# Software-pipelined decoder layer: turn schedule reordered, output norm deferred by one turn with a double-buffered accumulator, steps split, projection banks exchanged

A Trainium2 kernel in raw Bass, reviewed for correctness before it was run.

## The reference

~~~python
import numpy as np
import jax
import jax.numpy as jnp
def _softmax(x, axis=-1):
    return jax.nn.softmax(x, axis=axis)
def _gelu(x):
    return jax.nn.gelu(x, approximate=True)
def _silu(x):
    return jax.nn.silu(x)
def _sigmoid(x):
    return jax.nn.sigmoid(x)
def _layernorm(x, axis=-1, eps=1e-05):
    m = jnp.mean(x, axis=axis, keepdims=True)
    v = jnp.var(x, axis=axis, keepdims=True)
    return (x - m) / jnp.sqrt(v + eps)
def _scatter_add(tgt, idx, src, axis=0):
    return tgt.at[idx].add(src)
def _segment_sum(src, seg, n):
    return jax.ops.segment_sum(src, seg, n)
kernel_name = 'mk_decoder_postln_d1_seqx_r8_25d5a0'
def setup_inputs(seed: int=0):
    np.random.seed(seed)
    _w = jnp.asarray
    def _rec_inputs():
        import jax
        import jax.numpy as jnp
        _rk = jax.random.key(seed)
        x = 7.22e-05 + 1 * jax.random.normal(jax.random.fold_in(_rk, 1), (32, 128, 128), jnp.float32)
        _lenS = 128 - jax.random.randint(jax.random.fold_in(_rk, 7), (32,), 0, max(1, 128 // 4) + 1, jnp.int32)
        _lenS2 = 128 - jax.random.randint(jax.random.fold_in(_rk, 8), (32,), 0, max(1, 128 // 4) + 1, jnp.int32)
        _ctx_1024P = jax.random.normal(jax.random.fold_in(_rk, 11), (32, 16, 128), jnp.float32)
        _ctx_1024c = jax.random.dirichlet(jax.random.fold_in(_rk, 511), 0.3 * jnp.ones((16,), jnp.float32), (32, 128))
        _ctx_1024t = jnp.einsum('bsk,bkd->bsd', _ctx_1024c, _ctx_1024P)
        _ctx_1024t = _ctx_1024t * jax.lax.rsqrt(jnp.mean(jnp.square(_ctx_1024t)) + 1e-12) * 0.953939
        ctx_1024 = 4.13588e-05 + 0.999923 * (_ctx_1024t + 0.3 * jax.random.normal(jax.random.fold_in(_rk, 611), (32, 128, 128), jnp.float32))
        return (x, ctx_1024)
    x, ctx_1024 = _rec_inputs()
    def _L0_attn_setup():
        import jax, jax.numpy as jnp
        import numpy as np
        NUM_LANDMARKS = 64
        key = jax.random.key(seed)
        ks = jax.random.split(key, 4)
        B, S, D = (4, 512, 128)
        init = 0.02
        return {'hidden_states': jax.random.normal(ks[0], (B, S, D), dtype=jnp.float32), 'Wq': jax.random.normal(ks[1], (D, D), dtype=jnp.float32) * init, 'bq': jnp.zeros((D,), dtype=jnp.float32), 'Wk': jax.random.normal(ks[2], (D, D), dtype=jnp.float32) * init, 'bk': jnp.zeros((D,), dtype=jnp.float32), 'Wv': jax.random.normal(ks[3], (D, D), dtype=jnp.float32) * init, 'bv': jnp.zeros((D,), dtype=jnp.float32)}
    _L0_attn_all = _L0_attn_setup()
    _L0_attn_in = {k: v for k, v in _L0_attn_all.items() if k in ('Wq', 'bq', 'Wk', 'bk', 'Wv', 'bv')}
    del _L0_attn_all
    def _L0_xattn_setup():
        import jax, jax.numpy as jnp
        import numpy as np
        D_MODEL = 128
        N_HEADS = 16
        HEAD_DIM = D_MODEL // N_HEADS
        key = jax.random.key(seed)
        ks = jax.random.split(key, 6)
        B, S = (4, 256)
        query = jax.random.normal(ks[0], (B, S, D_MODEL), dtype=jnp.float32)
        key_value = jax.random.normal(ks[1], (B, S, D_MODEL), dtype=jnp.float32)
        scale = 1.0 / np.sqrt(D_MODEL)
        Wq = jax.random.normal(ks[2], (D_MODEL, D_MODEL), dtype=jnp.float32) * scale
        Wk = jax.random.normal(ks[3], (D_MODEL, D_MODEL), dtype=jnp.float32) * scale
        Wv = jax.random.normal(ks[4], (D_MODEL, D_MODEL), dtype=jnp.float32) * scale
        Wo = jax.random.normal(ks[5], (D_MODEL, D_MODEL), dtype=jnp.float32) * scale
        return {'query': query, 'key_value': key_value, 'Wq': Wq, 'Wk': Wk, 'Wv': Wv, 'Wo': Wo}
    _L0_xattn_all = _L0_xattn_setup()
    _L0_xattn_in = {k: v for k, v in _L0_xattn_all.items() if k in ('Wq', 'Wk', 'Wv', 'Wo')}
    del _L0_xattn_all
    def _L0_ffn_setup():
        import jax, jax.numpy as jnp
        import numpy as np
        B, S, D, H, O, E, K = (4, 256, 128, 256, 128, 8, 2)
        key = jax.random.key(seed)
        ks = jax.random.split(key, 8)
        x = jax.random.normal(ks[0], (B, S, D), dtype=jnp.float32)
        gate_w = jax.random.uniform(ks[1], (E, D), dtype=jnp.float32, minval=-1, maxval=1) * np.sqrt(6.0 / D)
        gate_b = jnp.zeros((E,), dtype=jnp.float32)
        w1 = jax.random.uniform(ks[2], (E, D, H), dtype=jnp.float32, minval=-1, maxval=1) * np.sqrt(6.0 / D)
        b1 = jnp.zeros((E, H), dtype=jnp.float32)
        w2 = jax.random.uniform(ks[3], (E, H, O), dtype=jnp.float32, minval=-1, maxval=1) * np.sqrt(6.0 / H)
        b2 = jnp.zeros((E, O), dtype=jnp.float32)
        return {'x': x, 'gate_w': gate_w, 'gate_b': gate_b, 'w1': w1, 'b1': b1, 'w2': w2, 'b2': b2}
    _L0_ffn_all = _L0_ffn_setup()
    _L0_ffn_in = {k: v for k, v in _L0_ffn_all.items() if k in ('gate_w', 'gate_b', 'w1', 'b1', 'w2', 'b2')}
    del _L0_ffn_all
    return {'x': x, 'ctx_1024': ctx_1024, 'L0_attn_Wq': _L0_attn_in['Wq'], 'L0_attn_bq': _L0_attn_in['bq'], 'L0_attn_Wk': _L0_attn_in['Wk'], 'L0_attn_bk': _L0_attn_in['bk'], 'L0_attn_Wv': _L0_attn_in['Wv'], 'L0_attn_bv': _L0_attn_in['bv'], 'L0_xattn_Wq': _L0_xattn_in['Wq'], 'L0_xattn_Wk': _L0_xattn_in['Wk'], 'L0_xattn_Wv': _L0_xattn_in['Wv'], 'L0_xattn_Wo': _L0_xattn_in['Wo'], 'L0_ffn_gate_w': _L0_ffn_in['gate_w'], 'L0_ffn_gate_b': _L0_ffn_in['gate_b'], 'L0_ffn_w1': _L0_ffn_in['w1'], 'L0_ffn_b1': _L0_ffn_in['b1'], 'L0_ffn_w2': _L0_ffn_in['w2'], 'L0_ffn_b2': _L0_ffn_in['b2']}
def reference(x, ctx_1024, L0_attn_Wq, L0_attn_bq, L0_attn_Wk, L0_attn_bk, L0_attn_Wv, L0_attn_bv, L0_xattn_Wq, L0_xattn_Wk, L0_xattn_Wv, L0_xattn_Wo, L0_ffn_gate_w, L0_ffn_gate_b, L0_ffn_w1, L0_ffn_b1, L0_ffn_w2, L0_ffn_b2):
    import jax
    import jax.numpy as jnp
    def _L0_attn_ref(hidden_states, Wq, bq, Wk, bk, Wv, bv):
        import jax, jax.numpy as jnp
        import numpy as np
        NUM_LANDMARKS = 64
        B, S, D = hidden_states.shape
        L = NUM_LANDMARKS
        q = hidden_states @ Wq + bq
        k = hidden_states @ Wk + bk
        v = hidden_states @ Wv + bv
        q = jax.nn.softmax(q, axis=-1)
        k = jax.nn.softmax(k, axis=-1)
        k_landmarks = k.reshape(B, L, S // L, D).mean(axis=2)
        kernel_1 = jnp.einsum('bqd,bkd->bqk', q, k_landmarks)
        kernel_2 = jnp.einsum('bkd,bld->bkl', k_landmarks, k)
        kernel_3 = k * v
        mid = jnp.einsum('bkl,bld->bkd', kernel_2, kernel_3)
        output = jnp.einsum('bqk,bkd->bqd', kernel_1, mid)
        return output
    def _L0_xattn_ref(query, key_value, Wq, Wk, Wv, Wo):
        import jax, jax.numpy as jnp
        import numpy as np
        D_MODEL = 128
        N_HEADS = 16
        HEAD_DIM = D_MODEL // N_HEADS
        B, S, _ = query.shape
        H, Dh = (N_HEADS, HEAD_DIM)
        q = (query @ Wq.T).reshape(B, S, H, Dh).transpose(0, 2, 1, 3)
        k = (key_value @ Wk.T).reshape(B, S, H, Dh).transpose(0, 2, 1, 3)
        v = (key_value @ Wv.T).reshape(B, S, H, Dh).transpose(0, 2, 1, 3)
        scale = Dh ** (-0.5)
        scores = jnp.einsum('bhqd,bhkd->bhqk', q, k) * scale
        causal = jnp.tril(jnp.ones((S, S), dtype=bool))
        scores = jnp.where(causal, scores, -jnp.inf)
        attn = jax.nn.softmax(scores, axis=-1)
        out = jnp.einsum('bhqk,bhkd->bhqd', attn, v)
        out = out.transpose(0, 2, 1, 3).reshape(B, S, H * Dh)
        return out @ Wo.T
    def _L0_ffn_ref(x, gate_w, gate_b, w1, b1, w2, b2):
        import jax, jax.numpy as jnp
        import numpy as np
        B, S, D, H, O, E, K = (4, 256, 128, 256, 128, 8, 2)
        logits = jnp.einsum('bsd,ed->bse', x, gate_w) + gate_b
        probs = jax.nn.softmax(logits, axis=-1)
        topk_vals, topk_idx = jax.lax.top_k(probs, K)
        h = jax.nn.relu(jnp.einsum('bsd,edh->bseh', x, w1) + b1)
        expert_out = jnp.einsum('bseh,eho->bseo', h, w2) + b2
        sel = jnp.take_along_axis(expert_out, topk_idx[..., None], axis=2)
        return jnp.sum(sel * topk_vals[..., None], axis=2)
    x = _layernorm(x + _L0_attn_ref(x, L0_attn_Wq, L0_attn_bq, L0_attn_Wk, L0_attn_bk, L0_attn_Wv, L0_attn_bv), axis=-1)
    x = _layernorm(x + _L0_xattn_ref(x, ctx_1024, L0_xattn_Wq, L0_xattn_Wk, L0_xattn_Wv, L0_xattn_Wo), axis=-1)
    x = _layernorm(x + _L0_ffn_ref(x, L0_ffn_gate_w, L0_ffn_gate_b, L0_ffn_w1, L0_ffn_b1, L0_ffn_w2, L0_ffn_b2), axis=-1)
    return x
_drawn_inputs = setup_inputs
def setup_inputs(seed=0):
    import zlib
    import numpy as np
    out = dict(_drawn_inputs(seed))
    spreads = {'L0_attn_bq': (0.0, 2.0),
     'L0_attn_bk': (0.0, 2.0),
     'L0_attn_bv': (0.0, 0.8),
     'L0_ffn_gate_b': (0.0, 0.1),
     'L0_ffn_b1': (0.0, 0.1),
     'L0_ffn_b2': (0.0, 0.1)}
    factors = {'L0_attn_Wq': 25.324, 'L0_attn_Wk': 8.0, 'L0_attn_Wv': 8.0}
    for name, (base, spread) in spreads.items():
        noise = np.random.default_rng([zlib.crc32(name.encode()), seed]).standard_normal(out[name].shape)
        drawn = base * np.exp(spread * noise) if base else spread * noise
        out[name] = jnp.asarray(drawn.astype(out[name].dtype))
    for name, factor in factors.items():
        out[name] = (out[name] * factor).astype(out[name].dtype)
    return out
~~~

## The kernel before

This version passed the check below.

Parts that the change does not touch are left out, as marked.

~~~python
import concourse.bass as bass
from concourse import mybir
from contextlib import ExitStack
F32 = mybir.dt.float32
BF16 = mybir.dt.bfloat16
F32R = mybir.dt.float32r
ALU = mybir.AluOpType
ACT = mybir.ActivationFunctionType
AX = mybir.AxisListType.X
P = 128
EPS = 1e-5
MASKED = -1e30
LOWEST = -3e38
def decoder_layer(nc, x, x_t, ctx_t, w_qkv, b_qkv, xwq_t, xwk_t, xwv_t, xwo_t, gate_t, gate_b, w1, b1, w2, b2, out):
    NB, S, D = x.shape
    E, _, HID = w1.shape
    GB = 2
    T = GB * S
    NG = NB // GB
    NH, DH = 16, 8
    NJ = NH // 2
    QUADS = NH // 4
    UNITS = GB * QUADS
    LAG = 2
    SCALE = float(DH) ** -0.5
    NHB = HID // P
    K_OUT = 32
    Q_PART = [0, 0, 0, 1, 1, 2]
    K_PART = [0, 1, 2, 0, 1, 0]
    TERMS = len(Q_PART)
    PAIR = 2 * DH
    M_ROW = TERMS * PAIR
    NMR = NJ * GB
    N_FILLS = 9
    assert D == P and S == P and NHB == 2 and M_ROW + 6 <= P
    with ExitStack() as ctx:
        def sb(name, shape, dt=F32):
            return ctx.enter_context(nc.sbuf_tensor(name, shape, dt))
        def sem(name):
            return ctx.enter_context(nc.semaphore(name))
# ... lines 41 to 72 left out
        sum1 = sb("sum1", [P, GB, 2])
        rs1 = sb("rs1", [P, GB, 2])
        kn = sb("kn", [P, GB, D])
        mkkv = sb("mkkv", [P, GB, 2, D])
        eqT = sb("eqT", [P, T])
        gh = sb("gh", [P, GB, 2, D])
# ... lines 79 to 98 left out
        r2 = sb("r2", [P, GB, D])
        x2 = sb("x2", [P, GB, D])
        x2T = sb("x2T", [P, T])
        x2_hi = sb("x2_hi", [P, T], F32R)
# ... lines 103 to 107 left out
        chosen = sb("chosen", [P, GB, E])
        lsh = sb("lsh", [P, GB, E])
        eg = sb("eg", [P, GB, E])
        gsum = sb("gsum", [P, GB])
        grec = sb("grec", [P, GB])
        gmul = sb("gmul", [P, GB, E])
        gates = sb("gates", [P, GB, P])
        gT = sb("gT", [P, GB, S])
        hs = sb("hs", [P, 2, NHB, T])
        acc = sb("acc", [P, GB, D])
        o_s = sb("o_s", [P, GB, D])
        stats = [sb(f"stats{n}", [P, GB, 6]) for n in range(3)]
        mv = [sb(f"mv{n}", [P, GB, 2]) for n in range(3)]
        veps = [sb(f"veps{n}", [P, GB]) for n in range(3)]
        rstd = [sb(f"rstd{n}", [P, GB]) for n in range(3)]
        W = [ctx.enter_context(nc.psum_tensor(f"W{n}", [P, 512], F32)) for n in range(5)]
        HB = [ctx.enter_context(nc.psum_tensor(f"HB{n}", [P, 512], F32)) for n in range(2)]
        YB = ctx.enter_context(nc.psum_tensor("YB", [P, 512], F32))
        const_step, dve_set, consts_ready = sem("const_step"), sem("dve_set"), sem("consts_ready")
# ... lines 127 to 130 left out
        gateb_in_stores = sem("gateb_in_stores")
        qkv_ps, mk_ps, eqT_ps, gh_ps, r_ps, attn_ps = (sem(n) for n in ("qkv_ps", "mk_ps", "eqT_ps", "gh_ps", "r_ps", "attn_ps"))
        x1T_ps, kq_ps, v_ps = (sem(n) for n in ("x1T_ps", "kq_ps", "v_ps"))
        s_ps, mT_ps, st_ps, av_ps, oo_ps, onT_ps, y_ps = (sem(n) for n in ("s_ps", "mT_ps", "st_ps", "av_ps", "oo_ps", "onT_ps", "y_ps"))
# ... lines 135 to 142 left out
        rden_done, on_done, r2_done, x2_done, x2_lo_done = (sem(n) for n in ("rden_done", "on_done", "r2_done", "x2_done", "x2_lo_done"))
        lg_done, top_step, sum_step, gates_done, acc0_done = (sem(n) for n in ("lg_done", "top_step", "sum_step", "gates_done", "acc0_done"))
        acc_done, o_done = sem("acc_done"), sem("o_done")
        stats_done = [sem(f"stats{n}_done") for n in range(3)]
        mv_done = [sem(f"mv{n}_done") for n in range(3)]
        sel_done = sem("sel_done")
        veps_done = [sem(f"veps{n}_done") for n in range(3)]
        rstd_done = [sem(f"rstd{n}_done") for n in range(3)]
        def wait(eng, s, value):
            if not (isinstance(value, int) and value <= 0):
                eng.wait_ge(s, value)
        def hold(eng, s, value):
            at_least = value if isinstance(value, int) else eng.snap(eng.to_reg(value))
            eng.wait_ge(consts_ready, 1)
            eng.wait_ge(s, at_least)
        def waits(eng, *pairs):
            known = [(s, v if isinstance(v, int) else eng.snap(eng.to_reg(v))) for s, v in pairs]
            for s, v in known:
                wait(eng, s, v)
        def turn(t, par, do):
            def run(step, back, *more):
                if not isinstance(t, int) or 0 <= t - back < NG:
                    do(step, t - back, (par + back) % 2, *more)
            run("project", 0)
            run("score_maxima", 1, 0)
# ... lines 168 to 172 left out
            run("gate_logits", 2)
            run("hidden", 2, 0)
            run("score_maxima", 1, 4)
            run("top_two", 2)
            run("hidden", 2, 1)
            run("score_maxima", 1, 5)
            run("weigh", 2)
            run("score_maxima", 1, 6)
            run("gates", 2)
            run("score_maxima", 1, 7)
            run("split_maxima", 1)
            run("gate_bias", 2)
            run("expert_out", 2, 0)
            run("landmarks", 0)
            run("hidden", 2, 2)
            run("send_maxima", 1)
            run("key_products", 0)
            run("project_k", 0)
            run("expert_out", 2, 1)
            run("combine_products", 0)
            run("hidden", 2, 3)
            run("self_output", 0)
            run("expert_out", 2, 2)
            run("split_k", 0)
            run("attend", 1, 0)
            run("attend", 1, 1)
            run("hidden", 2, 4)
            run("attend", 1, 2)
            run("expert_out", 2, 3)
            run("norm_x1", 0)
            run("attend", 1, 3)
            run("hidden", 2, 5)
            run("transpose_x1", 0)
            run("attend", 1, 4)
            run("expert_out", 2, 4)
            run("project_q", 0)
            run("attend", 1, 5)
            run("hidden", 2, 6)
            run("split_q", 0)
            run("attend", 1, 6)
            run("normalise", 1, 0)
            run("expert_out", 2, 5)
            run("attend", 1, 7)
            run("transpose_on", 1, 0)
            run("attend", 1, 8)
            run("hidden", 2, 7)
            run("cross_output", 1, 0)
            run("attend", 1, 9)
            run("expert_out", 2, 6)
            run("normalise", 1, 1)
            run("project_v", 0)
            run("transpose_on", 1, 1)
            run("expert_out", 2, 7)
            run("cross_output", 1, 1)
            run("norm_x2", 1)
            run("spread_q", 0)
            run("norm_out", 2)
        LOOP = (3, NG - 1)
        def pipeline(eng, do):
            for t in range(LOOP[0]):
                turn(t, t % 2, do)
            with eng.Fori(LOOP[0], LOOP[1] - 1, 2) as t:
                turn(t, LOOP[0] % 2, do)
                turn(t + 1, (LOOP[0] + 1) % 2, do)
            for t in range(LOOP[1], NG + 2):
                turn(t, t % 2, do)
        assert (LOOP[1] - LOOP[0]) % 2 == 0
        block = ctx.enter_context(nc.Block())
        @block.sync
        def _(sp):
            def load_tokens(g):
                wait(sp, qkv_ps, g * GB)
                sp.dma_start(xT_s[:, :], x_t[:, bass.ds(g * T, T)]).then_inc(xT_in, 16)
                wait(sp, r1_done, g * GB)
                sp.dma_start(x_s[:, :, :], x[bass.ds(g * GB, GB), :, :].rearrange("b s d -> s b d")).then_inc(x_in, 16)
            def load_context(g):
                waits(sp, (v_ps, g), (kq_ps, 2 * g))
                sp.dma_start(cT_s[:, :], ctx_t[:, bass.ds(g * T, T)]).then_inc(cT_in, 16)
            def do(step, g, par, *more):
                if step == "send_maxima":
                    sp.wait_ge(mT_done, g + 1)
                    for n in range(2):
                        sp.dma_start(q_zb[M_ROW + 3 * n:M_ROW + 3 * n + 3, n, :, :, :].rearrange("p j b s -> p (j b s)"),
                                     mT[3 * NMR * n:3 * NMR * (n + 1), :]).then_inc(m_in, 16)
                elif step == "load_next" and not (isinstance(g, int) and g == 0):
                    load_tokens(g)
                elif step in ("split_k", "split_q"):
                    q = step == "split_q"
                    if q:
                        waits(sp, (q_zb_done, 2 * g), (p1_done, 2 * g + 2))
                    else:
                        waits(sp, (st_ps, UNITS * (g - 1)), (p1_done, 2 * g + 1))
                    for part, done in ((0, None), (1, p2_done), (2, p3_done)):
                        if done:
                            sp.wait_ge(done, 2 * g + 1 + q)
                        for n in range(TERMS):
                            rows = slice(PAIR * n, PAIR * n + PAIR)
                            if (Q_PART if q else K_PART)[n] == part:
                                dst = q_dn[rows, :, :, :] if q else k_dn[rows, par, :, :, :]
                                sp.dma_start(dst.rearrange("d j b s -> d j (b s)"), parts[:, q, part, :]).then_inc(q_in if q else k_in, 16)
                elif step == "project_v" and not (isinstance(g, int) and g == NG - 1):
                    load_context(g + 1)
            sp.dma_start(wqkv_s[:, :].rearrange("p (w n) -> p w n", w=3), w_qkv.rearrange("w p n -> p w n")).then_inc(attn_w_in, 16)
            load_tokens(0)
            load_context(0)
            sp.dma_start(xwk_s[:, :], xwk_t).then_inc(xattn_w_in, 16)
            sp.dma_start(xwv_s[:, :], xwv_t).then_inc(xattn_w_in, 16)
            sp.dma_start(xwq_s[:, :], xwq_t).then_inc(xattn_w_in, 16)
            sp.dma_start(xwo_s[:, :], xwo_t).then_inc(xattn_w_in, 16)
            sp.wait_ge(dve_set, 3)
            sp.dma_start(gate_s[:, 0:E], gate_t).then_inc(expert_w_in, 16)
            sp.dma_start(b2_s[0:E, :], b2).then_inc(expert_w_in, 16)
            sp.dma_start(b1_s[:, :, :], b1).then_inc(expert_w_in, 16)
# ... lines 286 to 289 left out
        @block.gpsimd
        def _(pool):
            pool.dma_start(bias_bc[:, :], b_qkv.rearrange("(o n) -> o n", o=1).broadcast_to([P, 3 * D])).then_inc(bias_in, 16)
            pool.dma_start(gateb_s[:, :], gate_b.rearrange("(o n) -> o n", o=1).broadcast_to([P, E])).then_inc(gateb_in_stores, 16)
# ... lines 294 to 314 left out
            pool.affine_select(out=par_tmp[:, :], in_=par_tmp[:, :], compare_op=ALU.is_ge, fill=0.0,
                               base=DH - 1, pattern=[[PAIR, P // PAIR]], channel_multiplier=-1).then_inc(const_step, 1)
            def inverse_deviation(g, n):
                pool.wait_ge(mv_done[n], g + 1)
                pool.tensor_tensor(veps[n][:, :], mv[n][:, :, 1], eps_s[:, :], ALU.add).then_inc(veps_done[n], 1)
                pool.wait_ge(veps_done[n], g + 1)
                pool.tensor_tensor(rstd[n][:, :], veps[n][:, :], mhalf[:, :], ALU.pow).then_inc(rstd_done[n], 1)
            def do(step, g, par, *more):
                if step == "self_output":
                    inverse_deviation(g, 0)
                elif step == "attend":
                    for u in [more[0] - 1] if 1 <= more[0] <= UNITS else []:
                        hold(pool, exp_done, UNITS * g + u + 1)
                        pool.affine_select(out=at[:, u % 3, :, :], in_=at[:, u % 3, :, :], compare_op=ALU.is_ge, fill=0.0,
                                           base=0, pattern=[[0, 4], [1, S]], channel_multiplier=-1).then_inc(sel_done, 1)
                elif step == "norm_x2":
                    inverse_deviation(g, 1)
                elif step == "norm_out":
                    inverse_deviation(g, 2)
                    hold(pool, o_done, GB * (g + 1))
                    pool.dma_start(out[bass.ds(g * GB, GB), :, :].rearrange("b s d -> s b d"), o_s[:, :, :]).then_inc(gateb_in_stores, 16)
            pipeline(pool, do)
            pool.wait_ge(gateb_in_stores, 16 * (NG + 1))
        @block.scalar
        def _(act):
            def do(step, g, par, *more):
                if step == "hidden":
                    e = more[0]
                    act.wait_ge(h_ps, E * g + e + 1)
                    for n in range(NHB):
                        act.activation(hs[:, e % 2, n, :], HB[e % 2][:, n * T:n * T + T], ACT.Relu, bias=b1_s[:, e, n:n + 1]).then_inc(h_done, 1)
                elif step == "project":
                    for b in range(GB):
                        act.wait_ge(nmax_done, GB * g + b + 1)
                        if b == 0:
                            wait(act, eqT_ps, g)
                            wait(act, kv_done, GB * g)
                            wait(act, x1_done, GB * g)
                        for n in range(2):
                            act.activation(eqk[:, b, n, :], W[3 + b][:, n * D:n * D + D], ACT.Exp, bias=nmax1[:, b, n:n + 1],
                                           accum_out=sum1[:, b, n:n + 1]).then_inc(e_done, 1)
                elif step == "gate_bias":
                    act.wait_ge(gT_ps, g + 1)
                    act.activation(gT[:, :, :], W[2][:, 0:T].rearrange("p (b s) -> p b s", b=GB), ACT.Copy).then_inc(gT_done, 1)
                elif step == "weigh":
                    act.wait_ge(top_step, 7 * g + 6)
                    act.activation(eg[:, :, :], lsh[:, :, :], ACT.Exp).then_inc(eg_done, 1)
                elif step == "landmarks":
                    act.wait_ge(eqT_ps, g + 1)
                    act.activation(eqT[:, :], W[0][:, 0:T], ACT.Copy).then_inc(eqT_done, 1)
                    act.wait_ge(mk_ps, g + 1)
                    act.activation(mkkv[:, :, 0, :], W[1][:, 0:T].rearrange("p (b d) -> p b d", b=GB), ACT.Copy).then_inc(mk_done, 1)
                elif step == "send_maxima":
                    act.wait_ge(mT_ps, g + 1)
                    act.activation(mT[:, :], W[2][0:2 * 3 * NMR, 0:S // 2].bitcast(BF16), ACT.Copy).then_inc(mT_done, 1)
                elif step == "key_products":
                    act.wait_ge(gh_ps, g + 1)
                    act.activation(gh[:, :, :, :], W[0][:, :].rearrange("p (b n d) -> p b n d", b=GB, n=2), ACT.Copy).then_inc(gh_done, 1)
                elif step == "combine_products":
                    act.wait_ge(r_ps, g + 1)
                    act.activation(r_s[:, :, :], W[1][:, 0:T].rearrange("p (b d) -> p b d", b=GB), ACT.Copy).then_inc(r_done, 1)
                elif step == "transpose_x1":
                    act.wait_ge(x1T_ps, g + 1)
                    act.activation(x1T[:, :], W[4][:, 0:T], ACT.Copy).then_inc(x1T_done, 1)
                elif step in ("split_k", "split_q"):
                    q = step == "split_q"
                    act.wait_ge(kq_ps, 2 * g + 1 + q)
# ... lines 382 to 384 left out
                    act.activation(parts[:, q, 1, :], rest[:, q, :], ACT.Copy).then_inc(p2_done, 1)
                elif step == "attend":
                    for u in more if more[0] < UNITS else []:
                        act.wait_ge(st_ps, UNITS * g + u + 1)
                        wait(act, av_ps, UNITS * g + u - 2)
                        act.activation(at[:, u % 3, :, :], W[u % 2][:, :].rearrange("p (h s) -> p h s", h=4),
                                       ACT.Exp, scale=SCALE).then_inc(exp_done, 1)
                elif step == "normalise":
                    for b in more:
                        act.wait_ge(av_ps, UNITS * g + QUADS * (b + 1))
# ... lines 395 to 411 left out
        def _(pe):
            mm = nc.tensor.matmul
            def do(step, g, par, *more):
                first = isinstance(g, int) and g == 0
                if step == "gate_logits":
                    pe.wait_ge(x2T_done, g + 1)
                    pe.wait_ge(x2_lo_done, g + 1)
                    for b in range(GB):
                        last = mm(W[2][:, b * P:b * P + P], x2T[:, b * S:b * S + S], gate_s[:, :], start=True, stop=True)
                    last.then_inc(lg_ps, 1)
                elif step == "hidden":
                    e = more[0]
                    if e == 0:
# ... lines 425 to 427 left out
                    for n in range(NHB):
                        block_n = slice(n * P, n * P + P)
                        for w, v in ((w1_lo, x2_hi), (w1_hi, x2_lo), (w1_hi, x2_hi)):
                            last = mm(HB[e % 2][:, n * T:n * T + T], w[:, e, block_n], v[:, :], start=(w is w1_lo), stop=(w is w1_hi and v is x2_hi))
                    last.then_inc(h_ps, 1)
                elif step == "expert_out":
                    e = more[0]
                    pe.wait_ge(h_done, NHB * (E * g + e + 1))
                    wait(pe, acc_done, GB * (E * g + e))
                    for b in range(GB):
                        for n in range(NHB):
                            last = mm(YB[:, b * D:b * D + D], hs[:, e % 2, n, b * S:b * S + S], w2_s[:, e, n, :],
                                      start=(n == 0), stop=(n == NHB - 1))
                    last.then_inc(ye_ps, 1)
                elif step == "project":
                    pe.wait_ge(xT_in, 16 * (g + 1))
                    if first:
                        pe.wait_ge(attn_w_in, 16)
                        pe.wait_ge(bias_ready, 1)
                        pe.wait_ge(consts_ready, 1)
                    wait(pe, rest_done, 2 * g)
                    wait(pe, r2_done, GB * (g - 1))
                    for b in range(GB):
                        mm(W[3 + b][:, 0:3 * D], xT_s[:, b * S:b * S + S], wqkv_s[:, :], start=True, stop=False)
                        mm(W[3 + b][:, 0:3 * D], ones_b[:, :], bias_m[:, :], start=False, stop=True).then_inc(qkv_ps, 1)
                elif step == "score_maxima":
                    if more[0] == 0:
                        pe.wait_ge(k_in, 16 * TERMS * (g + 1))
                        pe.wait_ge(q_zb_done, 2 * (g + 1))
                        pe.wait_ge(vaug_done, g + 1)
                        wait(pe, exp_done, UNITS * g)
                    for u in more:
                        b, quad = u // QUADS, u % QUADS
                        if u >= 2:
                            pe.wait_ge(nm_done, UNITS * g + u - 1)
                        mm(W[u % 2][:, :], ident_b[:, :], mask4[:, :, :], start=True, stop=False, skip_group_check=True)
                        for c in range(4):
                            h = 4 * quad + c
                            last = mm(W[u % 2][:, c * S:c * S + S], q_zb[:, h % 2, h // 2, b, :], k_dn[:, par, h // 2, b, :],
                                      start=False, stop=(c == 3), skip_group_check=True)
                        last.then_inc(s_ps, 1)
                elif step == "gate_bias":
                    pe.wait_ge(gates_done, g + 1)
                    for b in range(GB):
                        last = nc.tensor.transpose(W[2][:, b * S:b * S + S], gates[:, b, :], ident[:, :])
                    last.then_inc(gT_ps, 1)
                    pe.wait_ge(gT_done, g + 1)
                    for b in range(GB):
                        last = mm(W[2][:, T + b * D:T + b * D + D], gT[:, b, :], b2_s[:, :], start=True, stop=True)
                    last.then_inc(b2_ps, 1)
                elif step == "landmarks":
                    pe.wait_ge(e_done, 2 * GB * (g + 1))
                    wait(pe, nm_done, UNITS * g)
                    for b in range(GB):
                        last = nc.tensor.transpose(W[0][:, b * S:b * S + S], eqk[:, b, 0, :], ident[:, :])
                    last.then_inc(eqT_ps, 1)
                    pe.wait_ge(kn_done, GB * (g + 1))
                    mm(W[1][:, 0:T], pairs[:, :], kn[:, :, :], start=True, stop=True).then_inc(mk_ps, 1)
                elif step == "send_maxima":
                    pe.wait_ge(nm_step, 4 * (g + 1))
                    wait(pe, acc0_done, g)
                    nc.tensor.transpose(W[2][0:2 * 3 * NMR, 0:S // 2].bitcast(BF16), nm_p[:, :, :, :].rearrange("p n k r -> p (n k r)"),
                                        ident_b[:, :]).then_inc(mT_ps, 1)
                elif step == "key_products":
# ... lines 492 to 494 left out
                    for b in range(GB):
                        last = mm(W[0][:, b * 2 * D:(b + 1) * 2 * D], kn[:, b, :], mkkv[:, b, :, :], start=True, stop=True)
                    last.then_inc(gh_ps, 1)
                elif step == "combine_products":
                    pe.wait_ge(gh_done, g + 1)
                    for b in range(GB):
                        last = mm(W[1][:, b * D:b * D + D], gh[:, b, 0, :], gh[:, b, 1, :], start=True, stop=True)
                    last.then_inc(r_ps, 1)
                elif step == "self_output":
                    pe.wait_ge(r_done, g + 1)
                    wait(pe, mT_done, g)
                    for b in range(GB):
                        last = mm(W[2][:, b * D:b * D + D], eqT[:, b * S:b * S + S], r_s[:, b, :], start=True, stop=True)
                    last.then_inc(attn_ps, 1)
                elif step == "project_k":
                    pe.wait_ge(cT_in, 16 * (g + 1))
                    pe.wait_ge(kv_done, GB * (g + 1))
                    if first:
                        pe.wait_ge(xattn_w_in, 64)
                    mm(W[4][:, 0:T], xwk_s[:, :], cT_s[:, :], start=True, stop=True).then_inc(kq_ps, 1)
                elif step == "transpose_x1":
                    pe.wait_ge(rest_done, 2 * g + 1)
# ... lines 517 to 520 left out
                elif step == "project_q":
                    pe.wait_ge(x1T_done, g + 1)
                    mm(W[4][:, T:2 * T], xwq_s[:, :], x1T[:, :], start=True, stop=True).then_inc(kq_ps, 1)
                elif step == "attend":
                    if more[0] == 0:
# ... lines 526 to 564 left out
                elif step == "cross_output":
                    for b in more:
                        pe.wait_ge(onT_done, GB * g + b + 1)
                        mm(W[2 + b][:, D:2 * D], onT[:, b, :], xwo_s[:, :], start=True, stop=True).then_inc(y_ps, 1)
                elif step == "transpose_x2":
                    pe.wait_ge(x2_done, GB * (g + 1))
# ... lines 571 to 578 left out
        def _(dve):
# ... lines 580 to 586 left out
            dve.tensor_copy(k_dn[:, :, :, :, :].rearrange("p r j b s -> p (r j) b s"), m_tmp[:, 0:1].unsqueeze(2).unsqueeze(3).broadcast_to([P, 2 * NJ, GB, S])).then_inc(dve_set, 1)
            dve.reduce_sum(parity[:, 0:1], par_tmp[:, :], AX).then_inc(dve_set, 1)
            dve.wait_ge(dve_set, N_FILLS + 3)
            dve.tensor_scalar(parity[:, 1:2], parity[:, 0:1], -1.0, 1.0, ALU.mult, ALU.add).then_inc(consts_ready, 1)
            dve.wait_ge(bias_in, 16)
            dve.tensor_copy(bias_p[:, 0, :], bias_bc[:, :]).then_inc(bias_step, 1)
# ... lines 593 to 599 left out
            dve.wait_ge(bias_step, 5)
            dve.scalar_tensor_tensor(bias_t[:, 1, :], bias_p[:, 1, :], ident[:, 1:2], bias_t[:, 0, :], ALU.mult, ALU.add).then_inc(bias_step, 1)
            dve.wait_ge(bias_step, 6)
            dve.scalar_tensor_tensor(bias_m[:, :], bias_p[:, 2, :], ident[:, 2:3], bias_t[:, 1, :], ALU.mult, ALU.add).then_inc(bias_ready, 1)
            def moments(g, n, src):
                for b in range(GB):
                    last = dve.bn_stats(stats[n][:, b, :], src[:, b, :])
# ... lines 607 to 610 left out
                last.then_inc(mv_done[n], 1)
            def norm(g, n, src, dst, done):
                dve.wait_ge(rstd_done[n], g + 1)
                for b in range(GB):
                    dve.tensor_scalar(dst[:, b, :], src[:, b, :], mv[n][:, b, 0:1], rstd[n][:, b:b + 1], ALU.subtract, ALU.mult).then_inc(done, 1)
            def do(step, g, par, *more):
                if step == "gate_logits":
                    dve.wait_ge(lg_ps, g + 1)
                    dve.tensor_tensor(lg[:, :, 0:E], W[2][:, 0:T].rearrange("p (b e) -> p b e", b=GB)[:, :, 0:E],
                                      gateb_s[:, :].unsqueeze(1).broadcast_to([P, GB, E]), ALU.add).then_inc(lg_done, 1)
                    hold(dve, lg_done, g + 1)
                    for b in range(GB):
                        dve.max(top[:, b, :], lg[:, b, 0:E]).then_inc(top_step, 1)
                    dve.wait_ge(top_step, 7 * g + 2)
                    dve.tensor_copy(two[:, :, 0:2], top[:, :, 0:2]).then_inc(top_step, 1)
# ... lines 626 to 632 left out
                elif step == "weigh":
                    dve.wait_ge(eg_done, g + 1)
                    dve.reduce_sum(gsum[:, :], eg[:, :, :], AX).then_inc(sum_step, 1)
                    dve.wait_ge(sum_step, 3 * g + 1)
                    dve.reciprocal(grec[:, :], gsum[:, :]).then_inc(sum_step, 1)
                    dve.wait_ge(top_step, 7 * g + 7)
                    dve.tensor_tensor(gmul[:, :, :], eg[:, :, :], chosen[:, :, :], ALU.mult).then_inc(sum_step, 1)
                elif step == "gates":
                    dve.wait_ge(sum_step, 3 * g + 3)
                    dve.tensor_tensor(gates[:, :, 0:E], gmul[:, :, :], grec[:, :].unsqueeze(2).broadcast_to([P, GB, E]), ALU.mult).then_inc(gates_done, 1)
                elif step == "gate_bias":
                    dve.wait_ge(b2_ps, g + 1)
                    dve.tensor_tensor(acc[:, :, :], W[2][:, T:2 * T].rearrange("p (b d) -> p b d", b=GB), x2[:, :, :], ALU.add).then_inc(acc0_done, 1)
                elif step == "expert_out":
                    e = more[0]
                    dve.wait_ge(ye_ps, E * g + e + 1)
                    for b in range(GB):
                        if e:
                            dve.wait_ge(acc_done, GB * (E * g + e - 1) + b + 1)
                        else:
                            dve.wait_ge(acc0_done, g + 1)
                        dve.scalar_tensor_tensor(acc[:, b, :], YB[:, b * D:b * D + D], gates[:, b, e:e + 1], acc[:, b, :],
                                                 ALU.mult, ALU.add).then_inc(acc_done, 1)
                elif step == "norm_x1":
                    norm(g, 0, r1, x1[:, par, :, :], x1_done)
                elif step == "norm_x2":
                    dve.wait_ge(r2_done, GB * (g + 1))
                    moments(g, 1, r2)
                    norm(g, 1, r2, x2, x2_done)
                    if isinstance(g, int) and g == 0:
                        dve.wait_ge(w1_hi_done, 1)
                        dve.tensor_tensor(w1_lo[:, :, :], w1_s[:, :, :], w1_hi[:, :, :].bitcast(F32), ALU.subtract).then_inc(w1_lo_done, 1)
                elif step == "norm_out":
                    dve.wait_ge(acc_done, GB * E * (g + 1))
                    moments(g, 2, acc)
                    dve.wait_ge(gateb_in_stores, 16 * (g + 1))
                    norm(g, 2, acc, o_s, o_done)
                elif step == "project":
                    for b in range(GB):
                        dve.wait_ge(qkv_ps, GB * g + b + 1)
                        wait(dve, e_done, 2 * GB * g)
                        dve.tensor_reduce(nmax1[:, b, :], W[3 + b][:, 0:2 * D].rearrange("p (n d) -> p n d", n=2), AX, ALU.max,
                                          negate=True).then_inc(nmax_done, 1)
                elif step == "spread_q":
                    dve.wait_ge(q_in, 16 * TERMS * (g + 1))
                    wait(dve, st_ps, UNITS * g)
                    for n in range(2):
                        dve.tensor_scalar(q_zb[:, n, :, :, :], q_dn[:, :, :, :], parity[:, n:n + 1], None, ALU.mult).then_inc(q_zb_done, 1)
                elif step == "score_maxima":
                    for u in more:
                        b, quad = u // QUADS, u % QUADS
                        dve.wait_ge(s_ps, UNITS * g + u + 1)
                        dve.tensor_reduce(nm[:, :, 2 * quad:2 * quad + 2, b], W[u % 2][:, :].rearrange("p (j r s) -> p r j s", j=2, r=2), AX,
                                          ALU.max, negate=True).then_inc(nm_done, 1)
                elif step == "split_maxima":
                    dve.wait_ge(nm_done, UNITS * (g + 1))
                    wait(dve, mT_ps, g)
                    src = nm[:, :, :, :].rearrange("p n j b -> p n (j b)")
                    res = nm_r[:, :, :, :].rearrange("p n j b -> p n (j b)")
                    dve.tensor_copy(nm_p[:, :, 0, :], src).then_inc(nm_step, 1)
                    dve.wait_ge(nm_step, 4 * g + 1)
                    dve.tensor_tensor(res, src, nm_p[:, :, 0, :], ALU.subtract).then_inc(nm_step, 1)
                    dve.wait_ge(nm_step, 4 * g + 2)
                    dve.tensor_copy(nm_p[:, :, 1, :], res).then_inc(nm_step, 1)
                    dve.wait_ge(nm_step, 4 * g + 3)
                    dve.tensor_tensor(nm_p[:, :, 2, :], res, nm_p[:, :, 1, :], ALU.subtract).then_inc(nm_step, 1)
                elif step == "landmarks":
                    for b in range(GB):
                        dve.wait_ge(e_done, 2 * GB * g + 2 * b + 2)
                        dve.reciprocal(rs1[:, b, :], sum1[:, b, :]).then_inc(rs1_done, 1)
                        dve.wait_ge(rs1_done, GB * g + b + 1)
                        dve.tensor_scalar(kn[:, b, :], eqk[:, b, 1, :], rs1[:, b, 1:2], None, ALU.mult).then_inc(kn_done, 1)
                    for b in range(GB):
                        dve.scalar_tensor_tensor(mkkv[:, b, 1, :], eqk[:, b, 1, :], rs1[:, b, 1:2], W[3 + b][:, 2 * D:3 * D],
                                                 ALU.mult, ALU.mult).then_inc(kv_done, 1)
                elif step == "self_output":
                    dve.wait_ge(x_in, 16 * (g + 1))
                    dve.wait_ge(attn_ps, g + 1)
                    for b in range(GB):
                        dve.scalar_tensor_tensor(r1[:, b, :], W[2][:, b * D:b * D + D], rs1[:, b, 0:1], x_s[:, b, :],
                                                 ALU.mult, ALU.add).then_inc(r1_done, 1)
                    dve.wait_ge(r1_done, GB * (g + 1))
                    moments(g, 0, r1)
                elif step in ("split_k", "split_q"):
                    q = step == "split_q"
                    dve.wait_ge(p1_done, 2 * g + 1 + q)
                    dve.tensor_tensor(rest[:, q, :], W[4][:, T * q:T * q + T], parts[:, q, 0, :], ALU.subtract).then_inc(rest_done, 1)
                    dve.wait_ge(p2_done, 2 * g + 1 + q)
                    dve.tensor_tensor(parts[:, q, 2, :], rest[:, q, :], parts[:, q, 1, :], ALU.subtract).then_inc(p3_done, 1)
                elif step == "normalise":
                    for b in more:
                        dve.wait_ge(oo_ps, GB * g + b + 1)
# ... lines 725 to 727 left out
                        dve.tensor_tensor(on[:, b, :].rearrange("p (h d) -> p h d", h=NH), heads[:, :, 0:DH],
                                          rden[:, b, :].unsqueeze(2).broadcast_to([P, NH, DH]), ALU.mult).then_inc(on_done, 1)
                elif step == "cross_output":
                    for b in more:
                        dve.wait_ge(y_ps, GB * g + b + 1)
                        dve.tensor_tensor(r2[:, b, :], W[2 + b][:, D:2 * D], x1[:, par, b, :], ALU.add).then_inc(r2_done, 1)
                elif step == "transpose_x2":
                    dve.wait_ge(x2T_done, g + 1)
# ... lines 736 to 738 left out
_ORDER = ["x", "x_t", "ctx_t", "w_qkv", "b_qkv", "xwq_t", "xwk_t", "xwv_t", "xwo_t", "gate_t", "gate_b", "w1", "b1", "w2", "b2"]
def kernel(**inputs):
# ... lines 741 to 746 left out
    e, hid = a["L0_ffn_b1"].shape
    def by_parity(w):
        return w.T.reshape(d, 8, 2, 8).transpose(0, 2, 3, 1).reshape(d, d)
    laid = {
# ... lines 751 to 768 left out
    for name in _ORDER:
        v = _np.ascontiguousarray(laid[name])
        arrays[f"in_{name}"] = v
        args.append(nc.dram_tensor(f"in_{name}", v.shape, _mybir.dt.from_np(v.dtype), kind="ExternalInput").ap())
    args.append(nc.dram_tensor("out_0", a["x"].shape, _mybir.dt.float32, kind="ExternalOutput").ap())
# ... lines 774 to 777 left out
~~~

## The change

The change rebalances the per-turn schedule so that engines spend less time waiting on each other. The output norm moves one turn later, behind an `acc` that now has two halves picked by group parity, and one extra turn drains it. The gate transpose, key normalisation and residual-token load become steps of their own, `spread_q` and `norm_x1` run earlier, and `project_v` runs after the last `transpose_on`. The two QKV projections swap PSUM banks, so batch 0 takes `W[4]` and batch 1 takes `W[3]`.

~~~diff
--- before.py
+++ after.py
@@ -113,9 +113,9 @@
         gmul = sb("gmul", [P, GB, E])
         gates = sb("gates", [P, GB, P])
         gT = sb("gT", [P, GB, S])
         hs = sb("hs", [P, 2, NHB, T])
-        acc = sb("acc", [P, GB, D])
+        acc = sb("acc", [P, 2, GB, D])
         o_s = sb("o_s", [P, GB, D])
         stats = [sb(f"stats{n}", [P, GB, 6]) for n in range(3)]
         mv = [sb(f"mv{n}", [P, GB, 2]) for n in range(3)]
         veps = [sb(f"veps{n}", [P, GB]) for n in range(3)]
@@ -179,71 +179,75 @@
             run("weigh", 2)
             run("score_maxima", 1, 6)
             run("gates", 2)
             run("score_maxima", 1, 7)
+            run("normalise_k", 0)
             run("split_maxima", 1)
+            run("transpose_gates", 2)
+            run("landmarks", 0)
             run("gate_bias", 2)
+            run("send_maxima", 1)
             run("expert_out", 2, 0)
-            run("landmarks", 0)
-            run("hidden", 2, 2)
-            run("send_maxima", 1)
             run("key_products", 0)
             run("project_k", 0)
+            run("hidden", 2, 2)
+            run("combine_products", 0)
             run("expert_out", 2, 1)
-            run("combine_products", 0)
+            run("self_output", 0)
+            run("load_next_x", -1)
+            run("split_k", 0)
             run("hidden", 2, 3)
-            run("self_output", 0)
-            run("expert_out", 2, 2)
-            run("split_k", 0)
             run("attend", 1, 0)
             run("attend", 1, 1)
+            run("expert_out", 2, 2)
+            run("norm_x1", 0)
+            run("attend", 1, 2)
             run("hidden", 2, 4)
-            run("attend", 1, 2)
+            run("attend", 1, 3)
             run("expert_out", 2, 3)
-            run("norm_x1", 0)
-            run("attend", 1, 3)
-            run("hidden", 2, 5)
             run("transpose_x1", 0)
             run("attend", 1, 4)
-            run("expert_out", 2, 4)
+            run("hidden", 2, 5)
             run("project_q", 0)
             run("attend", 1, 5)
-            run("hidden", 2, 6)
+            run("expert_out", 2, 4)
             run("split_q", 0)
             run("attend", 1, 6)
+            run("hidden", 2, 6)
             run("normalise", 1, 0)
+            run("attend", 1, 7)
             run("expert_out", 2, 5)
-            run("attend", 1, 7)
             run("transpose_on", 1, 0)
             run("attend", 1, 8)
-            run("hidden", 2, 7)
+            run("norm_out", 3)
             run("cross_output", 1, 0)
             run("attend", 1, 9)
+            run("spread_q", 0)
+            run("hidden", 2, 7)
+            run("normalise", 1, 1)
             run("expert_out", 2, 6)
-            run("normalise", 1, 1)
+            run("transpose_on", 1, 1)
             run("project_v", 0)
-            run("transpose_on", 1, 1)
+            run("cross_output", 1, 1)
             run("expert_out", 2, 7)
-            run("cross_output", 1, 1)
             run("norm_x2", 1)
-            run("spread_q", 0)
-            run("norm_out", 2)
         LOOP = (3, NG - 1)
         def pipeline(eng, do):
             for t in range(LOOP[0]):
                 turn(t, t % 2, do)
             with eng.Fori(LOOP[0], LOOP[1] - 1, 2) as t:
                 turn(t, LOOP[0] % 2, do)
                 turn(t + 1, (LOOP[0] + 1) % 2, do)
-            for t in range(LOOP[1], NG + 2):
+            for t in range(LOOP[1], NG + 3):
                 turn(t, t % 2, do)
         assert (LOOP[1] - LOOP[0]) % 2 == 0
         block = ctx.enter_context(nc.Block())
         @block.sync
         def _(sp):
-            def load_tokens(g):
+            def load_tokens_t(g):
                 wait(sp, qkv_ps, g * GB)
                 sp.dma_start(xT_s[:, :], x_t[:, bass.ds(g * T, T)]).then_inc(xT_in, 16)
+            def load_tokens(g):
                 wait(sp, r1_done, g * GB)
                 sp.dma_start(x_s[:, :, :], x[bass.ds(g * GB, GB), :, :].rearrange("b s d -> s b d")).then_inc(x_in, 16)
             def load_context(g):
                 waits(sp, (v_ps, g), (kq_ps, 2 * g))
@@ -254,8 +258,10 @@
                     for n in range(2):
                         sp.dma_start(q_zb[M_ROW + 3 * n:M_ROW + 3 * n + 3, n, :, :, :].rearrange("p j b s -> p (j b s)"),
                                      mT[3 * NMR * n:3 * NMR * (n + 1), :]).then_inc(m_in, 16)
                 elif step == "load_next" and not (isinstance(g, int) and g == 0):
+                    load_tokens_t(g)
+                elif step == "load_next_x" and not (isinstance(g, int) and g == 0):
                     load_tokens(g)
                 elif step in ("split_k", "split_q"):
                     q = step == "split_q"
                     if q:
@@ -272,8 +278,9 @@
                                 sp.dma_start(dst.rearrange("d j b s -> d j (b s)"), parts[:, q, part, :]).then_inc(q_in if q else k_in, 16)
                 elif step == "project_v" and not (isinstance(g, int) and g == NG - 1):
                     load_context(g + 1)
             sp.dma_start(wqkv_s[:, :].rearrange("p (w n) -> p w n", w=3), w_qkv.rearrange("w p n -> p w n")).then_inc(attn_w_in, 16)
+            load_tokens_t(0)
             load_tokens(0)
             load_context(0)
             sp.dma_start(xwk_s[:, :], xwk_t).then_inc(xattn_w_in, 16)
             sp.dma_start(xwv_s[:, :], xwv_t).then_inc(xattn_w_in, 16)
@@ -350,11 +357,11 @@
                             wait(act, eqT_ps, g)
                             wait(act, kv_done, GB * g)
                             wait(act, x1_done, GB * g)
                         for n in range(2):
-                            act.activation(eqk[:, b, n, :], W[3 + b][:, n * D:n * D + D], ACT.Exp, bias=nmax1[:, b, n:n + 1],
+                            act.activation(eqk[:, b, n, :], W[4 - b][:, n * D:n * D + D], ACT.Exp, bias=nmax1[:, b, n:n + 1],
                                            accum_out=sum1[:, b, n:n + 1]).then_inc(e_done, 1)
-                elif step == "gate_bias":
+                elif step == "transpose_gates":
                     act.wait_ge(gT_ps, g + 1)
                     act.activation(gT[:, :, :], W[2][:, 0:T].rearrange("p (b s) -> p b s", b=GB), ACT.Copy).then_inc(gT_done, 1)
                 elif step == "weigh":
                     act.wait_ge(top_step, 7 * g + 6)
@@ -447,10 +454,10 @@
                         pe.wait_ge(consts_ready, 1)
                     wait(pe, rest_done, 2 * g)
                     wait(pe, r2_done, GB * (g - 1))
                     for b in range(GB):
-                        mm(W[3 + b][:, 0:3 * D], xT_s[:, b * S:b * S + S], wqkv_s[:, :], start=True, stop=False)
-                        mm(W[3 + b][:, 0:3 * D], ones_b[:, :], bias_m[:, :], start=False, stop=True).then_inc(qkv_ps, 1)
+                        mm(W[4 - b][:, 0:3 * D], xT_s[:, b * S:b * S + S], wqkv_s[:, :], start=True, stop=False)
+                        mm(W[4 - b][:, 0:3 * D], ones_b[:, :], bias_m[:, :], start=False, stop=True).then_inc(qkv_ps, 1)
                 elif step == "score_maxima":
                     if more[0] == 0:
                         pe.wait_ge(k_in, 16 * TERMS * (g + 1))
                         pe.wait_ge(q_zb_done, 2 * (g + 1))
@@ -465,13 +472,14 @@
                             h = 4 * quad + c
                             last = mm(W[u % 2][:, c * S:c * S + S], q_zb[:, h % 2, h // 2, b, :], k_dn[:, par, h // 2, b, :],
                                       start=False, stop=(c == 3), skip_group_check=True)
                         last.then_inc(s_ps, 1)
-                elif step == "gate_bias":
+                elif step == "transpose_gates":
                     pe.wait_ge(gates_done, g + 1)
                     for b in range(GB):
                         last = nc.tensor.transpose(W[2][:, b * S:b * S + S], gates[:, b, :], ident[:, :])
                     last.then_inc(gT_ps, 1)
+                elif step == "gate_bias":
                     pe.wait_ge(gT_done, g + 1)
                     for b in range(GB):
                         last = mm(W[2][:, T + b * D:T + b * D + D], gT[:, b, :], b2_s[:, :], start=True, stop=True)
                     last.then_inc(b2_ps, 1)
@@ -641,18 +649,18 @@
                     dve.wait_ge(sum_step, 3 * g + 3)
                     dve.tensor_tensor(gates[:, :, 0:E], gmul[:, :, :], grec[:, :].unsqueeze(2).broadcast_to([P, GB, E]), ALU.mult).then_inc(gates_done, 1)
                 elif step == "gate_bias":
                     dve.wait_ge(b2_ps, g + 1)
-                    dve.tensor_tensor(acc[:, :, :], W[2][:, T:2 * T].rearrange("p (b d) -> p b d", b=GB), x2[:, :, :], ALU.add).then_inc(acc0_done, 1)
+                    dve.tensor_tensor(acc[:, par, :, :], W[2][:, T:2 * T].rearrange("p (b d) -> p b d", b=GB), x2[:, :, :], ALU.add).then_inc(acc0_done, 1)
                 elif step == "expert_out":
                     e = more[0]
                     dve.wait_ge(ye_ps, E * g + e + 1)
                     for b in range(GB):
                         if e:
                             dve.wait_ge(acc_done, GB * (E * g + e - 1) + b + 1)
                         else:
                             dve.wait_ge(acc0_done, g + 1)
-                        dve.scalar_tensor_tensor(acc[:, b, :], YB[:, b * D:b * D + D], gates[:, b, e:e + 1], acc[:, b, :],
+                        dve.scalar_tensor_tensor(acc[:, par, b, :], YB[:, b * D:b * D + D], gates[:, b, e:e + 1], acc[:, par, b, :],
                                                  ALU.mult, ALU.add).then_inc(acc_done, 1)
                 elif step == "norm_x1":
                     norm(g, 0, r1, x1[:, par, :, :], x1_done)
                 elif step == "norm_x2":
@@ -663,16 +671,16 @@
                         dve.wait_ge(w1_hi_done, 1)
                         dve.tensor_tensor(w1_lo[:, :, :], w1_s[:, :, :], w1_hi[:, :, :].bitcast(F32), ALU.subtract).then_inc(w1_lo_done, 1)
                 elif step == "norm_out":
                     dve.wait_ge(acc_done, GB * E * (g + 1))
-                    moments(g, 2, acc)
+                    moments(g, 2, acc[:, par, :, :])
                     dve.wait_ge(gateb_in_stores, 16 * (g + 1))
-                    norm(g, 2, acc, o_s, o_done)
+                    norm(g, 2, acc[:, par, :, :], o_s, o_done)
                 elif step == "project":
                     for b in range(GB):
                         dve.wait_ge(qkv_ps, GB * g + b + 1)
                         wait(dve, e_done, 2 * GB * g)
-                        dve.tensor_reduce(nmax1[:, b, :], W[3 + b][:, 0:2 * D].rearrange("p (n d) -> p n d", n=2), AX, ALU.max,
+                        dve.tensor_reduce(nmax1[:, b, :], W[4 - b][:, 0:2 * D].rearrange("p (n d) -> p n d", n=2), AX, ALU.max,
                                           negate=True).then_inc(nmax_done, 1)
                 elif step == "spread_q":
                     dve.wait_ge(q_in, 16 * TERMS * (g + 1))
                     wait(dve, st_ps, UNITS * g)
@@ -695,16 +703,16 @@
                     dve.wait_ge(nm_step, 4 * g + 2)
                     dve.tensor_copy(nm_p[:, :, 1, :], res).then_inc(nm_step, 1)
                     dve.wait_ge(nm_step, 4 * g + 3)
                     dve.tensor_tensor(nm_p[:, :, 2, :], res, nm_p[:, :, 1, :], ALU.subtract).then_inc(nm_step, 1)
-                elif step == "landmarks":
+                elif step == "normalise_k":
                     for b in range(GB):
                         dve.wait_ge(e_done, 2 * GB * g + 2 * b + 2)
                         dve.reciprocal(rs1[:, b, :], sum1[:, b, :]).then_inc(rs1_done, 1)
                         dve.wait_ge(rs1_done, GB * g + b + 1)
                         dve.tensor_scalar(kn[:, b, :], eqk[:, b, 1, :], rs1[:, b, 1:2], None, ALU.mult).then_inc(kn_done, 1)
                     for b in range(GB):
-                        dve.scalar_tensor_tensor(mkkv[:, b, 1, :], eqk[:, b, 1, :], rs1[:, b, 1:2], W[3 + b][:, 2 * D:3 * D],
+                        dve.scalar_tensor_tensor(mkkv[:, b, 1, :], eqk[:, b, 1, :], rs1[:, b, 1:2], W[4 - b][:, 2 * D:3 * D],
                                                  ALU.mult, ALU.mult).then_inc(kv_done, 1)
                 elif step == "self_output":
                     dve.wait_ge(x_in, 16 * (g + 1))
                     dve.wait_ge(attn_ps, g + 1)
~~~

## The check

The check is the build for the chip, then a run in the instruction-level simulator with its race detector on. The run must end, and the outputs must be finite and agree with the reference within bounds. The ways it can end:

A. it passes
B. a data race: two accesses to the same memory (SBUF, PSUM or DRAM) that nothing orders, a PSUM bank conflict among them
C. a semaphore race: a wait that different increments can meet, or an increment or clear that is not ordered with a wait and can change what the wait sees
D. deadlock or hang: instructions wait on each other for ever, whether the build finds the cycle, the simulator stops, or the run times out
E. NaN or inf turns up in an output or on the way
F. wrong values: finite, but they differ from the reference by more than the check allows
G. a read of memory that was never written or still holds another tile's data, or an access out of bounds
H. the build refuses the kernel: no space, an operand or instruction that the hardware rules do not allow, or a check of the builder such as low-precision accumulation
I. the chip stops the program with an error

## The review, before the run

All engines walk one step list. A wait on an earlier step is therefore safe from deadlock. The remaining risk is ordering that the old list supplied implicitly.

**Trip counts.** `norm_out` at back 3 runs for t = 3..18, giving groups 0..15 once each. The loop covers t = 3..14, so t-3 ≥ 0 and t+1 ≤ 15. The tail `range(LOOP[1], NG + 3)` reaches 18, and Pool's final wait `16 * (NG + 1)` still matches one gate load plus 16 stores.

**`acc`.** Group g uses half g%2 in `gate_bias`, `expert_out` and `norm_out`, since `par` is (t+back)%2. Half g%2 is rewritten at turn g+4, while `norm_out` reads it at turn g+3, both on DVE. `acc_done >= GB*E*(g+1)` holds even after the next group has added to the count. Slicing `acc[:, par, :, :]` again follows the existing `x1[:, par, :, :]` use.

**`o_s`.** `gateb_in_stores >= 16*(g+1)` means store g-1 has landed. Pool waits for `o_done` before the next store. Pool reaches `norm_out` after `attend` 8, so `sel_done` for unit 7 is already posted and PE's `attend` 9 cannot hang.

**Bank swap.** All four users (PE, DVE max, ACT exp, DVE kv) changed to `W[4 - b]`. PE waits for `rest_done >= 2*g` and `r2_done >= GB*(g-1)` before either batch, so both banks are covered. `project_k` waits for `kv_done >= GB*(g+1)`, covering both batches before `W[4]` is reused.

**`normalise_k`.** It waits on `e_done` per batch. The overwrite of `kn` and `mkkv` follows e_done(t), which follows PE's project(t), which follows the previous `key_products` in PE order. PE `landmarks` still waits for `kn_done`.

**`transpose_gates` / `gate_bias`.** PE's `gT_done` wait stays ahead of the b2 matmul. Only `W[0]` and `W[1]` work lies between them. `send_maxima` waits for `acc0_done >= g`, which includes this turn's `gate_bias`. `self_output` waits for `mT_done`.

**`spread_q` earlier.** It waits for `q_in` at 96*(g+1) and `st_ps >= UNITS*g`, so all score matmuls of the previous group are done. PE issues those by `attend` 7, before this step. `split_q`'s DMAs wait only on earlier steps or on the same step.

**Hidden/expert order.** hidden(e) still follows expert_out(e-2), so `hs[e % 2]` and `HB[e % 2]` are free. `YB` is guarded by `acc_done`.

**Split token load.** `xT_s` waits for `qkv_ps`, and `x_s` waits for `r1_done`. Group 0 is loaded up front, groups 1..15 at t = 0..14. SP now sends the maxima before it blocks on `r1_done`.

**`norm_x1`, `norm_x2`.** Their Pool partners come earlier or in the same step. `x1` has two halves, and `x2` is rewritten after `gate_bias` has read it.

**Size and numerics.** `acc` grows by 1 KiB per partition. No arithmetic changed.

**Least trusted place.** `project_v` now follows `transpose_on` 1, and its body is left out. DVE's visible steps contain no v copy, so ACT probably makes it. In the old order that copy preceded ACT's onT copy, so `onT_done` and then `r2_done` implied it. That implication is gone.

If v sat in `W[3]` or `W[4]` and relied on it, PE's next `project` would race. The explicit `pe.wait_ge(vaug_done, g + 1)` stands at the first `score_maxima`, beside the `exp_done` guard for `W[0]`/`W[1]`. That suggests v uses one of those banks, where the wait suffices. The bank swap also assumes that `W[4]` is free early.

Chances: A 79%, B 9%, C 2%, D 5%, E 1%, F 2%, G 1%, H 1%, I 0%.

Forecast: A

## The result

The version passed the check.

## Which parts matter

Each of these was run through the same check:

- the change without its part at lines 117 to 229 (from `acc = sb("acc", [P, GB, D])`) of the kernel before: was refused by the build ("IndexError: too many indices for AP: access pattern is 3-dimensional, but 4 were indexed /   line 233, in pipeline: turn(t, t % 2, do) /   line 184, in turn: run("gate_bias", 2)")
- the change without its part at lines 276 to 452 (from `load_tokens(0)`) of the kernel before: deadlocked ("DeadlockException: Deadlock detected! / simulate(): machine quiescent with 29 timeline(s) still parked — deadlock: /   core 0 I-1358: parked on SemWait { wait: SyncWait { sync_type: semaphore, id: 112, ant_name: Some("xT_in"), wait_mode: sem_ge_imm, wait_value: Some(16), wait_reg: None }, receive_overhead_ns: 12 }")
- the change without its part at lines 645 to 669 (from `dve.tensor_tensor(acc[:, :, :], W[2][:, T:2 * T].rearrange("p (b d) ->`) of the kernel before: was refused by the build ("AssertionError: tensor_tensor free size mismatch: AP[0] has 512 elements per partition, AP[1] has 256 elements per partition /   line 236, in pipeline: turn(t, t % 2, do) /   line 187, in turn: run("gate_bias", 2)")

## Why

The version passes. The reasons below come from the code. The runs with a part left out confirm only a few of them.

**`acc` and the later output norm.** In turn t, `run("gate_bias", 2)` starts the sum of group t-2, and `run("norm_out", 3)` further down the list reads group t-3. With t = 5, DVE writes group 3's sum before it has normalised group 2's, so a single `acc` would lose group 2. `par` is `(par + back) % 2`, so group 2 uses half 0 and group 3 half 1. Half 0 is next written for group 4 in turn 6, after `norm_out` of group 2 on the same DVE stream.

Two runs touch this part. Without the new declaration and list, the build refused the fourth index at `gate_bias`. With the old DVE writes and reads of `acc`, it refused 512 elements against 256 at the first of them. Both show that declaration and uses must change together. Deferring the norm over one buffer, with matching shapes, was not run; by the code it would lose a group's sum.

**Trip counts.** NG is 16. The loop runs turns 3 to 14 and the tail 15 to 18, so `norm_out` serves groups 0 to 15. Keeping `range(LOOP[1], NG + 2)` would drop group 15, and Pool's `pool.wait_ge(gateb_in_stores, 16 * (NG + 1))` would then lack one store (not run).

**The split load.** `load_tokens` no longer fills `xT_s`, so the prologue needs `load_tokens_t(0)`. The run without the part holding that line deadlocked.
- In code order, SP's prologue comes first and, of the two token buffers, fills only `x_s` there.
- PE's `pe.wait_ge(xT_in, 16 * (g + 1))` stands in turn 0's first step and asks for 16 at g = 0, the value in the message.
- SP's remaining sources of `xT_in` are loads of group 1 or later. Each stands behind `wait(sp, qkv_ps, g * GB)` with a value of at least 2.

PE therefore waits for a load that SP holds behind PE's own projection.

**Where the loads block.** `run("load_next_x", -1)` stands after `self_output`, which posts the `r1_done` it needs, and after `send_maxima`, so SP issues the maxima first.

**The bank swap.** The PE projection, the DVE maximum, the ACT exponential and the DVE k·v product all say `W[4 - b]`. Waits on `rest_done` and `r2_done` stand before both batches, and `project_k` waits for `kv_done` of both. A mismatch between engines was not isolated: the deadlocking run also left PE and ACT on `W[3 + b]`, but it stopped before that could show.

**Bank `W[2]`.** From `transpose_gates` to `self_output` in a turn, its users run in a chain: the transpose, ACT's copy (`gT_done`), the b2 matmul, DVE's read (`acc0_done`), the maxima transpose, ACT's copy (`mT_done`), and `self_output`. In turn t, `send_maxima` serves group t-1 and waits for `acc0_done` to reach t-1. That is exactly the count after this turn's `gate_bias`. `gate_logits` and batch 0 of `cross_output` also use this bank, outside that stretch.

**Expert buffers.** In the new list `hidden` e still follows `expert_out` e-2. PE waits there for `h_done`, so ACT has finished with `HB[e % 2]`, and PE order frees `hs[e % 2]`. `YB` waits on `acc_done`.

**`spread_q`.** It moved ahead of `hidden` 7, but `wait(dve, st_ps, UNITS * g)` still requires every score matmul of the previous group. ACT's wait for the last of them stands in `attend` 7, ahead of this step; the PE code that issues them is left out.

**Not settled.** The bodies of `project_v`, `transpose_on` and the PE side of `attend` are left out, so which banks v and the attention outputs use, and what frees them, cannot be read. The pass shows that the race detector found nothing there. No run separates the reordering from the rest, and no timing is shown.

## On a chip

The check was a build and a simulator run, so neither the speed the reordering aims at nor any run on a chip is shown. The Trainium skill's PSUM page says that two engines on the same bank and quadrant at once raise an error on the chip and can corrupt data. The order between different engines' uses of `W[2]`, `W[3]` and `W[4]` therefore carries over only as far as the semaphores enforce it, and part of that code is left out.

## The review in hindsight

The forecast was right. The deciding step was to count the waits again under the new list: `acc0_done` against `send_maxima`, the drain turns up to 18, the parity of `acc`, and all four users of `W[4 - b]`. It also noted "Group 0 is loaded up front", which the deadlocking run shows to be essential.

Two statements are thinner than they look. "groups 1..15 at t = 0..14" is given for both loads, but only `run("load_next_x", -1)` is printed; the turn offset of `load_next` is in lines left out. The `acc` paragraph shows when a half is rewritten, but not why one buffer would fail, namely that `gate_bias` of the next group now precedes `norm_out` in the same turn.

Its least trusted place, `project_v`, did not fail. The review marked its account of the v copy as inference, which was the right weight given that the body is not printed.

## What to carry to other kernels

When one load is split into two helpers, check the prologue as well as the steady state: here the run without the part that adds `load_tokens_t(0)` deadlocked on the first `xT_in` wait. When a buffer gains a dimension, find every use: leaving either the declaration (with the step list) or the DVE uses unchanged was refused by the build. When a run with a large part left out stops at build or at the first wait, do not count it as evidence for the other edits in that part.
